# A change to a kernel

A Trainium2 kernel in Tile. Each change is traced through the code before it is run; then its result is given, and at the end why.

## The inputs

The reference program's inputs, by name, type and shape:

~~~text
x: float32 [3125, 256]
src: int32 [53125]
dst: int32 [53125]
edge_weight: float32 [53125]
L0_gnn_W0: float32 [128, 256]
L0_gnn_b0: float32 [128]
L0_gnn_W1: float32 [128, 128]
L0_gnn_b1: float32 [128]
L0_mix_wq: float32 [256, 256]
L0_mix_wk: float32 [256, 256]
L0_mix_wv: float32 [256, 256]
L0_mix_wo: float32 [256, 256]
L0_mix_bo: float32 [256]
L0_mix_ln_k_g: float32 [64]
L0_mix_ln_k_b: float32 [64]
L0_mix_ln_v_g: float32 [64]
L0_mix_ln_v_b: float32 [64]
L0_ffn_gate_w: float32 [256, 8]
L0_ffn_gate_b: float32 [8]
L0_ffn_w1: float32 [8, 256, 1024]
L0_ffn_b1: float32 [8, 1024]
L0_ffn_w2: float32 [8, 1024, 256]
L0_ffn_b2: float32 [8, 256]
~~~

## The kernel

This version passes the check below. Parts that the changes do not touch are left out, as marked.

~~~python
from contextlib import ExitStack
import concourse.bass as bass
import concourse.tile as tile
from concourse import mybir
from concourse.masks import make_identity
from concourse._compat import with_exitstack
FP = mybir.dt.float32
BF = mybir.dt.bfloat16
I32 = mybir.dt.int32
AF = mybir.ActivationFunctionType
ALU = mybir.AluOpType
AX = mybir.AxisListType
PSUM = bass.MemoryType.PSUM
P = 128
N = 3125
D = 256
HD = 128
NE = 53125
NT = 25
NP = NT * P
LAST = N - (NT - 1) * P
SW = 512
STRIPS = [(0, 4), (4, 4), (8, 4), (12, 4), (16, 4), (20, 3), (23, 2)]
EL = 125
EK = NE // EL
EW = 5
NWIN = EK // EW
DUMP = NP * NP
GR = 5
NG = N // GR
GC = 125
NC = NG // GC
SLOT = 128
# ... lines 34 to 39 stand in the diff
BIG = 4
LOW = 208
F = 1024
FC = F // P
XROWS = NEXP * CAP
AHEAD = 10
FILL = 3
EARLY_AT = 3
EARLY = 2
# ... lines 49 to 55 left out
def gps_layer(ctx: ExitStack, tc: tile.TileContext, a: dict, out: bass.AP):
# ... lines 57 to 60 left out
    adj_rows = adj[0 : NP * NP].rearrange("(c r) one -> c (r one)", r=NP)
    const = ctx.enter_context(tc.tile_pool(name="const", bufs=1))
    keep = ctx.enter_context(tc.tile_pool(name="keep", bufs=1))
    small = ctx.enter_context(tc.tile_pool(name="small", bufs=3))
    ps_acc = ctx.enter_context(tc.tile_pool(name="ps_acc", bufs=2, space=PSUM))
    ps_mm = ctx.enter_context(tc.tile_pool(name="ps_mm", bufs=2, space=PSUM))
    def acc(side):
        return ps_acc.tile([P, SW], FP, tag=f"acc{side % 2}", name=f"acc{side % 2}")
    mm_pools = [ps_mm]
    held = {}
    def mm():
        mm_pools.append(mm_pools.pop(0))
        return mm_pools[-1].tile([P, SW], FP, tag="mm", name="mm")
    ident = const.tile([P, P], FP)
# ... lines 75 to 88 stand in the diff
        t = small.tile([P, 4], FP, tag="nt", name="nt")[:, :nt]
        nc.vector.tensor_scalar(v, var, EPS, None, op0=ALU.add)
        nc.vector.tensor_scalar(h, v.bitcast(I32), 1, None, op0=ALU.arith_shift_right)
        nc.vector.tensor_scalar(
            dst.bitcast(I32), h, -1.0, float(0x5F3759DF), op0=ALU.mult, op1=ALU.add
        )
        for _ in range(3):
            nc.vector.scalar_tensor_tensor(t, dst, -0.5, dst, op0=ALU.mult, op1=ALU.mult)
            nc.vector.tensor_tensor(t, t, v, ALU.mult)
            nc.vector.scalar_tensor_tensor(dst, t, 1.5, dst, op0=ALU.add, op1=ALU.mult)
    def transposed(dst, src, nt):
        for d in range(2):
            pt = mm()
            for j in range(nt):
                nc.tensor.transpose(
                    pt[:, j * P : (j + 1) * P], src[:, j, d * P : (d + 1) * P], ident
                )
            nc.scalar.copy(dst[:, d, : nt * P], pt[:, : nt * P])
    def softmax(dst, src, nt, w):
        mx = small.tile([P, 4], FP, tag="mx", name="mx")
        nc.vector.tensor_reduce(mx[:, :nt], src, AX.X, ALU.max)
        nc.vector.tensor_tensor(
            dst, src, mx[:, :nt, None].to_broadcast([P, nt, w]), ALU.subtract
        )
        nc.scalar.activation(dst, dst, AF.Exp)
        sm = small.tile([P, 4], FP, tag="sm", name="sm")
        nc.vector.tensor_reduce(sm[:, :nt], dst, AX.X, ALU.add)
        nc.vector.reciprocal(sm[:, :nt], sm[:, :nt])
        nc.vector.tensor_tensor(
            dst, dst, sm[:, :nt, None].to_broadcast([P, nt, w]), ALU.mult
        )
    def general():
        with ExitStack() as ph:
            build = ph.enter_context(tc.tile_pool(name="g_build", bufs=1))
            wide = ph.enter_context(tc.tile_pool(name="g_wide", bufs=4))
            junk = ph.enter_context(tc.tile_pool(name="g_junk", bufs=2))
            win = ph.enter_context(tc.tile_pool(name="g_win", bufs=4))
            zero = build.tile([P, NP], FP)
            nc.vector.memset(zero, 0.0)
            def key_of(dst, t_src, t_dst):
                ri = build.tile([EL, EK], I32, tag="ri", name="ri")
                ci = build.tile([EL, EK], I32, tag="ci", name="ci")
                nc.sync.dma_start(ri, t_src)
                nc.sync.dma_start(ci, t_dst)
                rf = build.tile([EL, EK], FP, tag="rf", name="rf")
                cf = build.tile([EL, EK], FP, tag="cf", name="cf")
                nc.vector.tensor_copy(rf, ri)
                nc.vector.tensor_copy(cf, ci)
                nc.vector.scalar_tensor_tensor(
                    dst, cf, float(NP), rf, op0=ALU.mult, op1=ALU.add
                )
            key_f = build.tile([EL, EK], FP)
            key_of(key_f, a["src"], a["dst"])
            nc.sync.dma_start(keys.rearrange("(p k) -> p k", k=EK), key_f)
            key_c = build.tile([EL, EK], FP)
            key_of(key_c, a["src_c"], a["dst_c"])
            di = build.tile([EL, EK], I32)
            nc.gpsimd.iota(
                di.rearrange("p (w j) -> p w j", j=EW), pattern=[[0, NWIN], [EL, EW]],
                base=DUMP, channel_multiplier=1,
            )
            to_dump = build.tile([EL, EK], FP)
            nc.vector.tensor_copy(to_dump, di)
            nc.vector.tensor_sub(to_dump, to_dump, key_c)
            ei = build.tile([EL, EW * EL], I32)
            nc.gpsimd.iota(ei, pattern=[[1, EW * EL]], base=0, channel_multiplier=-1)
            later = build.tile([EL, EW * EL], BF)
            nc.vector.tensor_scalar(later, ei, 0.0, None, op0=ALU.is_gt)
            sums = build.tile([EL, EK], FP)
            idx = build.tile([EL, EK], I32)
            for t in range(NT):
                nc.gpsimd.dma_start(adj_rows[t * P : (t + 1) * P, :], zero)
            nc.gpsimd.dma_start(
                adj[NP * NP :].rearrange("(p f) one -> p (f one)", p=P), zero[:, :EW]
            )
            def window(w):
                kb = wide.tile([P, EW * EL], FP, tag="kb", name="kb")
                vb = wide.tile([P, EW * EL], FP, tag="vb", name="vb")
                nc.sync.dma_start(kb, rows_all(keys, w * EW * EL, EW * EL))
                nc.sync.dma_start(vb, rows_all(a["edge_weight"], w * EW * EL, EW * EL))
                seen = win.tile([EL, EW], FP, tag="seen", name="seen")
                for j in range(EW):
                    k = w * EW + j
                    key = key_c[:, k : k + 1]
                    n = (j + 1) * EL
                    jk = junk.tile([EL, EW * EL], FP, tag="jk", name="jk")
                    nc.vector.scalar_tensor_tensor(
                        jk[:, :n], kb[:EL, :n], key, vb[:EL, :n], op0=ALU.is_equal, op1=ALU.mult,
                        accum_out=sums[:, k : k + 1],
                    )
                    n = (EW - j) * EL
                    jb = junk.tile([EL, EW * EL], BF, tag="jb", name="jb")
                    nc.vector.scalar_tensor_tensor(
                        jb[:, :n], kb[:EL, j * EL :], key, later[:, :n], op0=ALU.is_equal,
                        op1=ALU.mult, accum_out=seen[:, j : j + 1],
                    )
                cols = slice(w * EW, (w + 1) * EW)
                nc.vector.scalar_tensor_tensor(
                    seen, seen, 0.0, to_dump[:, cols], op0=ALU.is_gt, op1=ALU.mult
                )
                nc.vector.tensor_add(idx[:, cols], seen, key_c[:, cols])
                for k in range(w * EW, (w + 1) * EW):
# ... lines 191 to 197 left out
                    if k > w * EW:
                        tc.declare_no_dep(
                            sc.ins, group=f"window{w}", reason="cells of a window are distinct"
# ... lines 201 to 205 left out
    def load_part(pool, s, q):
        t0, nt = STRIPS[s]
        c0, w = t0 * P, min(nt * P, N - t0 * P)
        at = pool.tile([P, CH, SW], FP, tag="at", name="at")
        r0, full = q * CH * P, min(CH, (N - q * CH * P) // P)
# ... lines 211 to 214 left out
        if full < CH:
            nc.sync.dma_start(at[:LAST, full, :w], adj_rows[r0 + full * P : N, c0 : c0 + w])
        return at
    def multiply(ps, stationary, s, c, a_rows):
        t0, nt = STRIPS[s]
        w = min(nt * P, N - t0 * P)
        k = P if c < NT - 1 else LAST
        for d in range(len(ps)):
            nc.tensor.matmul(
                ps[d][:, :w], stationary(c, d)[:k], a_rows[:k, :w],
                start=(c == 0), stop=(c == NT - 1),
            )
    def load_constants():
# ... lines 228 to 232 left out
        nc.sync.dma_start(b0, a["b0"].rearrange("(p one) -> p one", one=1))
# ... lines 234 to 242 left out
        for i, name in enumerate(("ln_k_g", "ln_v_g", "ln_k_b", "ln_v_b")):
# ... lines 244 to 256 left out
        tok = const.tile([P, NT], I32)
        nc.gpsimd.iota(tok, pattern=[[P, NT]], base=0, channel_multiplier=1)
        s_idx = const.tile([P, NT], I32)
# ... lines 260 to 263 left out
        key_base = const.tile([1, NEXP], FP)
        nc.vector.tensor_copy(key_base, ki)
        held.update(
            w0T=w0T, w1T=w1T, b0=b0, b1=b1, gate_b=gate_b, gate_c=gate_c, ones=ones, upto=upto,
            rev=rev, qi=qi, run=run, tok=tok, s_idx=s_idx, key_base=key_base, ln=ln,
        )
        def finish():
            pm = mm()
            for d in range(2):
# ... lines 273 to 283 stand in the diff
    def layer(net, runs):
        xa = keep.tile([P, NT, D], FP, tag="xa", name="xa")
# ... lines 286 to 295 stand in the diff
            mv = small.tile([P, 4, 2], FP, tag="mv", name="mv")[:, :nt, :]
            for j in range(nt):
                st = small.tile([P, 6], FP, tag="st", name="st")
                nc.vector.bn_stats(st, xa[:, t0 + j, :])
                nc.vector.bn_aggr(mv[:, j, :], st)
            rs = small.tile([P, 4], FP, tag="rs", name="rs")[:, :nt]
            nc.scalar.activation(rs, mv[:, :, 1], AF.Sqrt, bias=eps_t, scale=1.0)
            mid[s] = mv, rs
        def norm_b(s):
            t0, nt = STRIPS[s]
            mv, rs = mid[s]
            nc.vector.reciprocal(rs, rs)
            nmr = small.tile([P, 4], FP, tag="nmr0", name="nmr0")[:, :nt]
            nc.vector.scalar_tensor_tensor(
                nmr, mv[:, :, 0], -1.0, rs, op0=ALU.mult, op1=ALU.mult
            )
            for j in range(nt):
                nc.scalar.activation(
# ... lines 314 to 345 stand in the diff
            ti = find.tile([P, NG], I32)
            nc.gpsimd.iota(ti, pattern=[[GR, NG]], base=0, channel_multiplier=0)
            gi = find.tile([P, NC], I32)
            nc.gpsimd.iota(gi, pattern=[[GR * GC, NC]], base=0, channel_multiplier=GR)
            si = find.tile([P, P], I32)
            nc.gpsimd.iota(si, pattern=[[1, P]], base=0, channel_multiplier=0)
            thr = find.tile([P, NG], FP)
            nc.vector.tensor_copy(thr, ti)
            g_thr = build.tile([P, NC], FP)
# ... lines 355 to 372 stand in the diff
                nc.tensor.matmul(
                    p[:GC, : EK + 2], part[:, c * GC : (c + 1) * GC], tab, start=True, stop=True
                )
                nc.vector.scalar_tensor_tensor(
                    lt, p[:GC, :EK], g_thr[:GC, one], ones_f[:GC], op0=ALU.is_lt,
                    op1=ALU.mult, accum_out=start[:, one],
                )
                nc.vector.tensor_tensor(start[:, one], start[:, one], p[:GC, EK + 1 :][:, :1], ALU.add)
                nc.vector.tensor_scalar(
                    start_i[:, one], start[:, one], float(NE - SLOT), 0.0, op0=ALU.min, op1=ALU.max
                )
            sources, targets = (
# ... lines 385 to 391 stand in the diff
                ends = prep.tile([GC, 2, SLOT], I32, tag="ends", name="ends")
                for dst, of in (
                    (ends[:, 0, :], sources), (ends[:, 1, :], targets), (q[:, 3, :], weights)
                ):
                    nc.gpsimd.indirect_dma_start(
                        out=dst,
                        out_offset=None,
                        in_=of,
                        in_offset=bass.IndirectOffsetOnAxis(ap=start_i[:, c : c + 1], axis=0),
# ... lines 401 to 407 stand in the diff
                    cut[:, 0, :], ends[:, 0, :], 7, None, op0=ALU.arith_shift_right
                )
# ... lines 410 to 486 stand in the diff
                    p = ps_b.tile([P, SW], FP, tag="b", name="b") if j0 % 8 else acc(1)
                    for j in range(nj):
                        nc.tensor.matmul(
                            p[:GP, j * P : (j + 1) * P], lhs[:, j0 + j], rhs[:, j0 + j],
                            start=True, stop=True,
                        )
                    nc.scalar.copy(
# ... lines 494 to 499 stand in the diff
                nc.sync.dma_start(rows[:112], st[:112, :ng, :])
                nc.sync.dma_start(rows[112:GP], st[112:GP, :ng, :])
            def load_rows(s, c):
                at = first_a.tile([P, SW], FP, tag="a0", name="a0")
                k = P if c < NT - 1 else LAST
# ... lines 505 to 517 stand in the diff
            def take():
                s, c, rows = ready.pop(0)
# ... lines 520 to 540 stand in the diff
                    for _ in range(2):
                        ask()
                while len(ready) > 2 and ready[0][0] == 0:
                    take()
            sums[1] = [acc(1) for _ in range(2)]
            while todo:
                ask()
                take()
            while ready:
                take()
            total = mm()
            nc.tensor.matmul(total[:1, :NC], held["ones"][:GC, 0:1], matched, start=True, stop=True)
            found = build.tile([1, 1], FP)
            nc.vector.tensor_reduce(found, total[:1, :NC], AX.X, ALU.add)
            held["found"] = keep.tile([1, 1], FP, tag="found", name="all_found")
            nc.vector.tensor_scalar(held["found"], found, float(NE), None, op0=ALU.is_equal)
            ph.close()
            return sums
        sums = {}
        if runs:
            with tc.manual_schedule():
# ... lines 562 to 572 stand in the diff
        apool = parts.enter_context(tc.tile_pool(name="apool", bufs=5))
        held_h = parts.enter_context(ExitStack())
        hold = held_h.enter_context(tc.tile_pool(name="hold", bufs=1))
        hT = hold.tile([P, 2, NP], FP)
        nc.vector.memset(hT[:, :, N:], 0.0)
        def to_hT(s, ps):
            t0, nt = STRIPS[s]
            c0, w = t0 * P, min(nt * P, N - t0 * P)
            nc.vector.tensor_copy(hT[:, 0, c0 : c0 + w], ps[0][:, :w])
            nc.scalar.copy(hT[:, 1, c0 : c0 + w], ps[1][:, :w])
        if runs:
            to_hT(0, sums[0])
        w0T, w1T, b0, b1, gate_b, gate_c, ones = (
            held[x] for x in ("w0T", "w1T", "b0", "b1", "gate_b", "gate_c", "ones")
        )
        upto, rev, qi, run, tok, s_idx, key_base = (
            held[x] for x in ("upto", "rev", "qi", "run", "tok", "s_idx", "key_base")
        )
        ln = held["ln"]
        nc.vector.memset(run, 0.0)
        nc.vector.tensor_copy(run[:1, :], qi)
# ... lines 594 to 607 stand in the diff
        nc.vector.memset(kvT, 0.0)
        kvp = att_scope.enter_context(tc.tile_pool(name="kvp", bufs=2, side="right"))
        def spmm(s, stationary, n, between=lambda i: None, ps=None):
            first = AHEAD // CH if ps else 0
            ps = ps or [acc(s) for _ in range(n)]
            for q in range(first, NT // CH):
                at = load_part(apool, s, q)
                for i in range(CH):
                    multiply(ps, stationary, s, q * CH + i, at[:, i, :])
                between(s * (NT // CH) + q)
            return ps
        ps_kv = att_scope.enter_context(tc.tile_pool(name="ps_kv", bufs=1, space=PSUM))
        pk = [ps_kv.tile([P, P], FP, tag=f"kv{hp}", name=f"pk{hp}") for hp in range(2)]
        def kv_tile(t):
            pkv = mm()
            for d in range(2):
                nc.tensor.matmul(
                    pkv, xnT[:, d, t * P : (t + 1) * P], w_kv[:, d, :],
# ... lines 626 to 632 left out
            nc.vector.tensor_tensor(
                kv, p3, mean[:, :, None].to_broadcast([P, 8, 64]), ALU.subtract
# ... lines 635 to 641 left out
            nc.vector.tensor_tensor(kv, kv, rs[:, :, None].to_broadcast([P, 8, 64]), ALU.mult)
            k4 = kv.rearrange("p (i h) d -> p i h d", i=2)
            nc.vector.tensor_tensor(
                k4, k4, ln[:, 0:2, None, :].to_broadcast([P, 2, 4, 64]), ALU.mult
            )
            nc.vector.tensor_tensor(
                k4, k4, ln[:, 2:4, None, :].to_broadcast([P, 2, 4, 64]), ALU.add
            )
            n = P if t < NT - 1 else LAST
            for hp in range(2):
                nc.tensor.matmul(
                    pk[hp], kv[:n, 4 + 2 * hp : 6 + 2 * hp, :], kv[:n, 2 * hp : 2 * hp + 2, :],
                    start=(t == 0), stop=(t == NT - 1),
                )
        def mix_weights():
            for hp in range(2):
                for s in range(2):
                    r = slice(64 * s, 64 * s + 64)
                    nc.vector.tensor_scalar_mul(kvT[r, hp, r], pk[hp][r, r], 1.0 / N)
# ... lines 661 to 672 left out
        def mix_tiles(t0, nt):
            p = mm()
            for j in range(nt):
                for d in range(2):
                    nc.tensor.matmul(
                        p[:, j * D : (j + 1) * D],
                        xnT[:, d, (t0 + j) * P : (t0 + j + 1) * P], w_mix[:, d, :],
                        start=(d == 0), stop=(d == 1),
                    )
            x = xa[:, t0 : t0 + nt, :]
# ... lines 683 to 685 left out
            nc.vector.tensor_tensor(x, x, b_o[:, None, :].to_broadcast([P, nt, D]), ALU.add)
        steps = []
        for t in range(NT):
            steps.append(lambda t=t: kv_tile(t))
        steps += [mix_weights] + [None] * 2
        steps += [lambda t=t: mix_tiles(t, min(2, NT - t)) for t in range(0, NT, 2)]
# ... lines 692 to 694 left out
        for s, (t0, nt) in enumerate(STRIPS):
            c0, w = t0 * P, min(nt * P, N - t0 * P)
            if s or not runs:
                ps = spmm(
                    s, xn_block, 2, lambda i: beside(i - NT // CH - AHEAD // CH), sums.get(s)
# ... lines 700 to 709 left out
            nc.vector.tensor_copy(
                g[:, t0 : t0 + nt, :], pg[:, : nt * HD].rearrange("p (t d) -> p t d", d=HD)
            )
            if s == FILL:
                empty = hold.tile([P, XW], FP)
                nc.vector.tensor_scalar(
                    empty, hT[:, 0, (FILL + 1) * SW - XW : (FILL + 1) * SW], 0.0, 0.0, op0=ALU.is_lt, op1=ALU.mult
# ... lines 717 to 719 left out
                nc.gpsimd.dma_start(
                    xbuf[: n * P, :].rearrange("(p t) d -> p t d", p=P),
                    empty[:, None, :].to_broadcast([P, n, XW]),
                )
                nc.gpsimd.dma_start(xbuf[n * P :, :], empty[: XROWS - n * P, :])
        late = keep.tile([P, NT, D], FP, tag="xn", name="late")
        s0, h_hi = late[:, :, :HD], late[:, :, HD:]
        def padded(p, t0, nt, func, **how):
            w = min(nt * P, N - t0 * P)
# ... lines 729 to 733 left out
        for s, (t0, nt) in enumerate(STRIPS):
            (p,) = spmm(s, lambda c, d: g[:, c, :], 1, lambda i: beside(i + (len(STRIPS) - 1) * NT // CH - AHEAD // CH))
            zT = padded(p, t0, nt, AF.Identity, bias=b0, scale=1.0)
            pz = mm()
            for j in range(nt):
                nc.tensor.transpose(
                    pz[:, j * P : (j + 1) * P], zT[:, j * P : (j + 1) * P], ident
                )
            softmax(
                s0[:, t0 : t0 + nt, :], pz[:, : nt * P].rearrange("p (t d) -> p t d", d=HD), nt, HD
            )
            lo = zpool.tile([P, 4, HD], FP, tag="lo", name="lo")
            for j in range(0, nt, 2):
                m = min(2, nt - j)
                t = t0 + j
                pt = mm()
                for i in range(m):
                    for d in range(2):
                        nc.tensor.transpose(
                            pt[:, i * D + d * P : i * D + (d + 1) * P],
                            hT[:, d, (t + i) * P : (t + i + 1) * P], ident,
                        )
                h3 = pt[:, : m * D].rearrange("p (t d) -> p t d", d=D)
                nc.scalar.copy(h_hi[:, t : t + m, :], h3[:, :, HD:])
# ... lines 758 to 761 left out
            x = xa[:, t0 : t0 + nt, :HD]
            nc.vector.tensor_tensor(x, x, lo[:, :nt, :], ALU.add)
        att_scope.close()
        held_h.close()
        mm_pools.append(net.enter_context(tc.tile_pool(name="ps_m2", bufs=2, space=PSUM)))
        net.callback(mm_pools.remove, mm_pools[-1])
        wts_0 = net.enter_context(tc.tile_pool(name="wts_0", bufs=EARLY, side="right"))
        xe_0 = net.enter_context(tc.tile_pool(name="xe_0", bufs=EARLY, side="right"))
        fin = net.enter_context(tc.tile_pool(name="fin", bufs=4, side="right"))
        hm_0 = net.enter_context(tc.tile_pool(name="hm_0", bufs=EARLY, side="right"))
        xeT_0 = net.enter_context(tc.tile_pool(name="xeT_0", bufs=1, side="right"))
        normed = net.enter_context(tc.tile_pool(name="normed", bufs=2, side="right"))
        masks = net.enter_context(tc.tile_pool(name="masks", bufs=2, side="right"))
        ranked = net.enter_context(tc.tile_pool(name="ranked", bufs=1, side="right"))
# ... lines 776 to 786 left out
        def of_keep(tag):
            flat = keep.tile([P, NT, D], FP, tag=tag, name="w_" + tag).rearrange("p t d -> p (t d)")
# ... lines 789 to 795 left out
        def expert_weights(space, queue, e):
            one = bass.ds(e, 1)
            w1, w2, b1_e, b2_e = space
            queue.dma_start(w1[:, None], f_w1[:, one])
            queue.dma_start(w2[:, None], f_w2[:, one])
            queue.dma_start(b1_e[:, None], f_b1[:, one])
            queue.dma_start(b2_e[:, None], f_b2[one, :].partition_broadcast(P))
            return w1, w2, b1_e, b2_e
        def early_experts():
# ... lines 805 to 807 left out
            nc.vector.scalar_tensor_tensor(
                key, total[:1, :NEXP], 8.0, key_base, op0=ALU.mult, op1=ALU.add
# ... lines 810 to 815 left out
            nc.vector.tensor_scalar(num, num, -1.0, float(NEXP - 1), op0=ALU.mult, op1=ALU.add)
            row = ranked.tile([1, NEXP], I32, name="first_row")
            nc.vector.tensor_scalar(row, num, float(CAP), None, op0=ALU.mult)
# ... lines 819 to 824 left out
            early = []
            for r in range(EARLY):
                e = nc.gpsimd.value_load(num[0:1, r : r + 1], min_val=0, max_val=NEXP - 1)
                early.append(expert_weights(of_pool(wts_0), nc.gpsimd, e))
            gate = ranked.tile([1, NEXP], FP, name="gate_early")
            gate_ins = tc.keep_in_program_order(nc.gpsimd.dma_start(gate, xbuf[0:1, :NEXP]))
            with tc.issue_after(gate_ins.ins):
                for r in range(EARLY):
                    at = nc.gpsimd.value_load(
                        row[0:1, r : r + 1], min_val=0, max_val=(NEXP - 1) * CAP
# ... lines 835 to 839 left out
                    early[r] = early[r], xe, HALF, space_0
            return early, num, row, full, low
# ... lines 842 to 845 left out
        def turned(xe, slots, xeT, early):
            tiles = [(c, min(P, slots - c)) for c in range(0, slots, P)]
            xs = normed.tile([P, 2, D], FP, tag="xs", name="xs")
            for j, (c, n) in enumerate(tiles):
                norm = nc.vector.tensor_scalar(
                    xs[:n, j, :], xe[:n, j, :D], xe[:n, j, D : D + 1], xe[:n, j, D + 1 : D + 2],
                    op0=ALU.mult, op1=ALU.add,
                )
                if early:
                    tc.keep_in_program_order(norm)
            pt = mm()
            for d in range(2):
                for j, (c, n) in enumerate(tiles):
                    nc.tensor.transpose(
                        pt[:, d * HALF + c : d * HALF + c + n],
                        xs[:n, j, d * P : (d + 1) * P], ident[:n, :n],
                    )
            nc.scalar.copy(xeT[:, :, :slots], pt.rearrange("p (d s) -> p d s", d=2)[:, :, :slots])
# ... lines 864 to 874 left out
        def apart(group, ins):
            tc.declare_no_dep(ins.ins, group=group, reason="tokens have rows of their own")
            tc.add_to_no_dep_group(group, ins.ins)
        def outer(hm, xe, w2, b2_e, slots, group):
            for j, c in enumerate(range(0, slots, P)):
                n = min(P, slots - c)
                p = mm()
                for f in range(FC):
# ... lines 883 to 886 left out
                    if f == FC // 2 - 1:
                        yield
# ... lines 889 to 891 left out
                for i in range(3):
                    mk = masks.tile([P, D], I32, tag="mk", name="mk")[:n]
                    if i == 0:
                        nc.vector.tensor_scalar(mk, y, FMAX, None, op0=ALU.is_gt)
# ... lines 896 to 899 left out
                    nc.vector.copy_predicated(y, mk, lim[:n, i : i + 1].to_broadcast([n, D]))
                nc.vector.tensor_tensor(y, y, xe[:n, j, :D], ALU.add)
                sc = nc.gpsimd.indirect_dma_start(
# ... lines 903 to 908 left out
                    bounds_check=N - 1,
# ... lines 910 to 912 left out
                if c + P < slots:
                    yield
        def outer_end(*half):
            for _ in outer(*half):
                pass
        front = []
        def chain(group, halves):
            for (w1, w2, b1_e, b2_e), xe, slots, space in halves:
                xeT, hm = space()
                turned(xe, slots, xeT, group == "early")
                yield
                if front:
                    yield from outer(*front.pop())
                inner(xeT, hm, w1, b1_e, slots)
                front.append((hm, xe, w2, b2_e, slots, group))
                yield
# ... lines 929 to 934 left out
        strip = routing.enter_context(tc.tile_pool(name="strip", bufs=2, side="right"))
        rpool = routing.enter_context(tc.tile_pool(name="rpool", bufs=3, side="right"))
        def tail(s, p):
            t0, nt = STRIPS[s]
            tiles = slice(t0, t0 + nt)
# ... lines 940 to 943 left out
            def wide_(v):
                return v[:, :, None].to_broadcast([P, nt, NEXP])
            stats = small.tile([P, 4, 2, 6], FP, tag="stats", name="stats")
            for j in range(nt):
                nc.vector.bn_stats(stats[:, j, 0, :], xa[:, t0 + j, :HD])
            zT = padded(p, t0, nt, AF.Copy)
# ... lines 950 to 955 left out
            yield
            s1 = strip.tile([P, 4, HD], FP, tag="s1", name="s1")[:, :nt, :]
            nc.vector.tensor_tensor(
                s1, pz[:, : nt * HD].rearrange("p (t d) -> p t d", d=HD),
                b1[:, None, :].to_broadcast([P, nt, HD]), ALU.add,
# ... lines 961 to 971 left out
            tc.keep_in_program_order(nc.scalar.copy(x[:, :, :HD], xa[:, tiles, :HD]))
            nc.gpsimd.tensor_copy(rows[:, :, D + 3].bitcast(I32), tok[:, tiles])
            nc.vector.reciprocal(sm, sm)
            for j in range(nt):
                nc.vector.scalar_tensor_tensor(
                    s1[:, j, :], s1[:, j, :], sm[:, j : j + 1], h_hi[:, t0 + j, :],
                    op0=ALU.mult, op1=ALU.add,
                )
            nc.scalar.activation(s1, s1, AF.Tanh)
            nc.vector.tensor_tensor(x[:, :, HD:], xa[:, tiles, HD:], s1, ALU.add)
            xT = strip.tile([P, 2, SW], FP, tag="xT", name="xT")
            transposed(xT, x, nt)
            yield
# ... lines 985 to 991 left out
            yield
# ... lines 993 to 999 left out
            nc.vector.tensor_tensor(
                logit, pg[:, : nt * NEXP].rearrange("p (t e) -> p t e", e=NEXP), wide_(rs), ALU.mult
            )
            nc.vector.tensor_tensor(
                logit, logit, gate_b[:, None, :].to_broadcast([P, nt, NEXP]), ALU.add
# ... lines 1005 to 1009 left out
            nc.vector.tensor_tensor(oh, oh, rev[:, None, :].to_broadcast([P, nt, NEXP]), ALU.mult)
            first = st1("first")
            nc.vector.tensor_reduce(first, oh, AX.X, ALU.max)
            nc.vector.tensor_tensor(oh, oh, wide_(first), ALU.is_equal)
            pp = mm()[:, : nt * NEXP]
            p3 = pp.rearrange("p (t e) -> p t e", e=NEXP)
            nc.tensor.matmul(
                pp, ones, run[:, None, :].to_broadcast([P, nt, NEXP]), start=True, stop=False
            )
            for j in range(nt - 1):
                nc.tensor.matmul(
                    p3[:, j + 1 :, :], ones,
                    oh[:, j : j + 1, :].to_broadcast([P, nt - 1 - j, NEXP]), start=False, stop=False,
                )
            nc.tensor.matmul(pp, upto, oh, start=False, stop=True)
            yield
            nc.vector.tensor_copy(rows[:, :, D], rs)
            nc.vector.scalar_tensor_tensor(
                rows[:, :, D + 1], mv[:, :, 0], -1.0, rs, op0=ALU.mult, op1=ALU.mult
# ... lines 1029 to 1032 left out
            nc.vector.tensor_scalar(
                end, first, -float(CAP), float((NEXP + 1) * CAP), op0=ALU.mult, op1=ALU.add
            )
            took = st("took")
            nc.vector.tensor_tensor(took, oh, p3, ALU.mult)
            row = st1("row")
            nc.vector.tensor_reduce(row, took, AX.X, ALU.add)
            nc.vector.tensor_tensor(end, row, end, ALU.is_ge)
            nc.vector.scalar_tensor_tensor(
                s_idx[:, tiles], end, float(FAR), row, op0=ALU.mult, op1=ALU.add
# ... lines 1043 to 1048 left out
            for j in range(nt):
                t = t0 + j
                n = P if t < NT - 1 else LAST
# ... lines 1052 to 1060 left out
            full = min(nt, NT - 1 - t0)
            def base(at, src):
                w = tc.keep_in_program_order(nc.sync.dma_start(at, src))
                if s > EARLY_AT:
                    apart("early", w)
            base(
                out[t0 * P : (t0 + full) * P, :].rearrange("(t p) d -> p t d", p=P), x[:, :full, :]
            )
            if full < nt:
                base(out[(t0 + full) * P : N, :], x[:LAST, full, :])
        with tc.manual_schedule(engines={mybir.EngineType.PE}):
            behind = iter(())
            end = len(STRIPS) - 1
            for s in range(len(STRIPS)):
                at = (0, 2, 3, 4) if s < end else (0, 4)
                (p,) = spmm(
                    s, lambda c, d: s0[:, c, :], 1,
                    lambda i: next(behind, None) if i % (NT // CH) in at else None,
                )
                if s < end:
                    for _ in behind:
                        pass
                    behind = tail(s, p)
                if s == EARLY_AT + 1 and runs:
                    early, num, row, full, low = early_experts()
            last = tail(end, p)
            parts.close()
            wts = net.enter_context(tc.tile_pool(name="wts", bufs=2))
# ... lines 1089 to 1094 left out
            if runs:
                fetched = {r: weights(r) for r in (BIG, EARLY)}
# ... lines 1097 to 1105 left out
            else:
                fetched = {}
# ... lines 1108 to 1236 left out
~~~

## The check

Each version is built for the chip and then run in the instruction-level simulator with its race detector on. The run must end, and the outputs must be finite and agree with the reference within bounds. A version can fail by a data race, a semaphore race, a deadlock, NaN or inf, wrong values, a read of memory that it has not written, or a refusal by the build. The simulator fills memory that was never written with NaN and refuses most reads of bytes that still belong to an earlier tile. Tile gives a tile its slot at its first write; tiles of one tag take their slots in the order in which the code first writes them, while other ready work may be reordered; a deadlock over slots is found when the kernel is built.

## Change 1, to the kernel above

~~~diff
--- before.py
+++ after.py
@@ -34,6 +34,8 @@
 CA = NP // P
 GP = GR * CA
 GB = 16
+NORM = 5
+X_PIECES = [(0, 12), (12, NT)]
 NEXP = 8
 CAP = 489
 HALF = 2 * P
@@ -75,14 +77,14 @@
     make_identity(nc, ident)
     eps_t = const.tile([P, 1], FP)
     nc.vector.memset(eps_t, EPS)
-    def load_tiles(dst, src, t0, t1):
+    def load_tiles(queue, dst, src, t0, t1):
         full = min(t1, NT - 1)
         if full > t0:
-            nc.scalar.dma_start(
+            queue.dma_start(
                 dst[:, t0:full, :], src[t0 * P : full * P, :].rearrange("(t p) d -> p t d", p=P)
             )
         if t1 == NT:
-            nc.scalar.dma_start(dst[:LAST, NT - 1, :], src[(NT - 1) * P : N, :])
+            queue.dma_start(dst[:LAST, NT - 1, :], src[(NT - 1) * P : N, :])
     def inv_sqrt(dst, var, nt):
         v = small.tile([P, 4], FP, tag="nv", name="nv")[:, :nt]
         h = small.tile([P, 4], I32, tag="nh", name="nh")[:, :nt]
@@ -273,11 +275,12 @@
                 nc.tensor.matmul(
                     pm[:, :NEXP], ones, gate_w[:, d, :], start=(d == 0), stop=(d == 1)
                 )
+            yield
             nc.vector.scalar_tensor_tensor(
                 gate_c, pm[:, None, :NEXP].to_broadcast([P, 2, NEXP]), -1.0 / D, gate_w,
                 op0=ALU.mult, op1=ALU.add,
             )
-        return finish
+        return finish()
     def network(runs):
         with ExitStack() as net:
             layer(net, runs)
@@ -286,10 +289,10 @@
         xn = keep.tile([P, NT, D], FP, tag="xn", name="xn")
         def xn_block(c, d):
             return xn[:, c, d * P : (d + 1) * P]
-        def load_x():
-            nc.vector.memset(xa[:, NT - 1, :], 0.0)
-            for t0, t1 in ((0, 4), (4, 12), (12, NT)):
-                load_tiles(xa, a["x"], t0, t1)
+        def load_x(queue, t0, t1):
+            if t1 == NT:
+                nc.vector.memset(xa[:, NT - 1, :], 0.0)
+            load_tiles(queue, xa, a["x"], t0, t1)
         mid = {}
         def norm_a(s):
             t0, nt = STRIPS[s]
@@ -314,32 +317,37 @@
                     xn[:, t0 + j, :], xa[:, t0 + j, :], AF.Identity, bias=nmr[:, j : j + 1],
                     scale=rs[:, j : j + 1],
                 )
+        def norm_c(s):
+            t0, nt = STRIPS[s]
             mid[s] = [mm() for d in range(2)]
             for d, pt in enumerate(mid[s]):
                 for j in range(nt):
                     nc.tensor.transpose(
                         pt[:, j * P : (j + 1) * P], xn[:, t0 + j, d * P : (d + 1) * P], ident
                     )
-        def norm_c(s):
+        def norm_d(s):
             t0, nt = STRIPS[s]
             for d, pt in enumerate(mid.pop(s)):
                 nc.scalar.copy(xnT[:, d, t0 * P : (t0 + nt) * P], pt[:, : nt * P])
         att_scope = net.enter_context(ExitStack())
         xt_pool = att_scope.enter_context(tc.tile_pool(name="xt_pool", bufs=1, side="right"))
         xnT = xt_pool.tile([P, 2, NP], FP)
+        w_kv = xt_pool.tile([P, 2, 2 * D], FP)
+        def load_w_kv():
+            nc.gpsimd.dma_start(w_kv, a["wkv"].rearrange("(c p) n -> p c n", p=P))
         def from_runs():
             ph = net.enter_context(ExitStack())
             build = ph.enter_context(tc.tile_pool(name="build", bufs=1))
             prep = ph.enter_context(tc.tile_pool(name="prep", bufs=2))
             ps_b = ph.enter_context(tc.tile_pool(name="ps_b", bufs=2, space=PSUM))
+            seek = ph.enter_context(tc.tile_pool(name="seek", bufs=1))
             early = ExitStack()
             find = early.enter_context(tc.tile_pool(name="find", bufs=1))
             tab_i = find.tile([EL, EK + 1], I32)
-            tab = find.tile([EL, EK + 2], FP)
+            tab = seek.tile([EL, EK + 2], FP)
             nc.vector.memset(tab_i[:, EK:], 1 << 30)
             nc.sync.dma_start(tab_i[:, :EK], a["dst"])
             nc.scalar.dma_start(tab_i[: EL - 1, EK:], a["dst"][1:, 0:1])
-            load_x()
             finish = load_constants()
             fi = find.tile([P, 1], I32)
             nc.gpsimd.iota(fi, pattern=[[0, 1]], base=0, channel_multiplier=EK)
@@ -355,18 +363,23 @@
             nc.vector.tensor_copy(g_thr, gi)
             steps_f = build.tile([P, P], FP)
             nc.vector.tensor_copy(steps_f, si)
-            ones_f = find.tile([P, EK], FP)
+            steps_w = build.tile([P, P, 2], BF)
+            nc.scalar.copy(steps_w, steps_f[:, :, None].to_broadcast([P, P, 2]))
+            ones_f = seek.tile([P, EK], FP)
             nc.vector.memset(ones_f, 1.0)
             nc.vector.tensor_copy(tab[:, EK + 1 :], fi[:EL])
             nc.vector.tensor_copy(tab[:, : EK + 1], tab_i)
-            part = find.tile([EL, NG], FP)
-            nc.vector.tensor_scalar(part, thr[:EL], tab[:, EK : EK + 1], None, op0=ALU.is_le)
-            nc.vector.scalar_tensor_tensor(
-                part, thr[:EL], tab[:, 0:1], part, op0=ALU.is_gt, op1=ALU.mult
-            )
+            part = seek.tile([EL, NG], FP)
+            for g in (slice(0, GC), slice(GC, NG)):
+                nc.vector.tensor_scalar(
+                    part[:, g], thr[:EL, g], tab[:, EK : EK + 1], None, op0=ALU.is_le
+                )
+                nc.vector.scalar_tensor_tensor(
+                    part[:, g], thr[:EL, g], tab[:, 0:1], part[:, g], op0=ALU.is_gt, op1=ALU.mult
+                )
             start = build.tile([GC, NC], FP)
             start_i = build.tile([GC, NC], I32)
-            lt = find.tile([GC, EK], FP)
+            lt = seek.tile([GC, EK], FP)
             def search(c):
                 one = slice(c, c + 1)
                 p = mm()
@@ -385,7 +398,8 @@
                 a[x].rearrange("p (k one) -> (p k) one", one=1) for x in ("src", "dst")
             )
             weights = a["edge_weight"].rearrange("(e one) -> e one", one=1)
-            edge = build.tile([P, 4, NG], FP)
+            edge = build.tile([P, 2, NG], FP)
+            edge_h = build.tile([P, 2, NG + NG % 2], BF)
             matched = build.tile([GC, NC], FP)
             def gather(c):
                 q = prep.tile([GC, 4, SLOT], FP, tag="q", name="q")
@@ -401,7 +415,7 @@
                     )
                 return q, ends
             turned_c = set()
-            def turn(c, q, ends):
+            def turn_ends(c, q, ends):
                 turned_c.add(c)
                 cut = prep.tile([GC, 2, SLOT], I32, tag="cut", name="cut")
                 nc.vector.tensor_scalar(
@@ -410,77 +424,109 @@
                 nc.vector.tensor_scalar(
                     cut[:, 1, :], ends[:, 0, :], 127, None, op0=ALU.bitwise_and
                 )
+                nc.vector.tensor_copy(q[:, 1:3, :], cut)
                 nc.vector.tensor_tensor(
                     q[:, 0, :], ends[:, 1, :], g_thr[:GC, c : c + 1].to_broadcast([GC, SLOT]),
                     ALU.subtract,
                 )
-                nc.vector.tensor_copy(q[:, 1:3, :], cut)
+            def turn_some(c, q, dst, *which):
                 pt = mm()
-                for i in range(4):
+                for i, of in enumerate(which):
                     nc.tensor.transpose(
-                        pt[:, i * GC : (i + 1) * GC], q[:, i, :], ident[:GC, :GC]
+                        pt[:, i * GC : (i + 1) * GC], q[:, of, :], ident[:GC, :GC]
                     )
                 nc.scalar.copy(
-                    edge[:, :, c * GC : (c + 1) * GC],
-                    pt[:, : 4 * GC].rearrange("p (i g) -> p i g", g=GC),
-                )
+                    dst[:, :, c * GC : (c + 1) * GC],
+                    pt[:, : 2 * GC].rearrange("p (i g) -> p i g", g=GC),
+                )
+            def count(c, q):
                 hit = prep.tile([GC, SLOT], FP, tag="hit", name="hit")
                 nc.vector.tensor_scalar(hit, q[:, 0, :], float(GR) - 0.5, None, op0=ALU.is_lt)
                 nc.vector.scalar_tensor_tensor(
                     hit, q[:, 0, :], -0.5, hit, op0=ALU.is_gt, op1=ALU.mult,
                     accum_out=matched[:, c : c + 1],
                 )
+            def turn(c, q, ends):
+                turn_ends(c, q, ends)
+                turn_some(c, q, edge_h, 1, 2)
+                turn_some(c, q, edge, 0, 3)
+                count(c, q)
+            early.close()
             fetched = []
-            for c in range(NC):
+            for c in range(2):
                 search(c)
-                if c < 2:
-                    fetched.append(gather(c))
-                if c == 1:
-                    norm_a(0)
-            early.close()
-            norm_b(0)
-            norm_a(1)
-            norm_c(0)
-            norm_b(1)
-            norm_c(1)
+                fetched.append(gather(c))
+                if c == 0:
+                    load_x(nc.gpsimd, *X_PIECES[0])
+            load_x(nc.gpsimd, *X_PIECES[1])
+            turn_ends(0, *fetched[0])
+            turn_some(0, fetched[0][0], edge_h, 1, 2)
+            turn_some(0, fetched[0][0], edge, 0, 3)
             sel = ph.enter_context(tc.tile_pool(name="sel", bufs=3))
+            spread = ph.enter_context(tc.tile_pool(name="spread", bufs=2))
             pre = ph.enter_context(tc.tile_pool(name="pre", bufs=2))
-            stage = ph.enter_context(tc.tile_pool(name="stage", bufs=2))
-            first_a = ph.enter_context(tc.tile_pool(name="first_a", bufs=6))
+            wide = ph.enter_context(tc.tile_pool(name="wide", bufs=2))
+            stage = ph.enter_context(tc.tile_pool(name="stage", bufs=3))
+            first_a = ph.enter_context(tc.tile_pool(name="first_a", bufs=8))
             ps_0 = [acc(0) for _ in range(2)]
-            some = {}
-            def selections(g0):
-                ng = min(3 * GB, NG - g0)
-                row, blk, _, val = (edge[:, i, g0 : g0 + ng, None] for i in range(4))
+            some, made = {}, {}
+            last = NG // GB
+            def selections(b, nb):
+                g0 = b * GB
+                ng = min(nb * GB, NG - g0)
+                row, val = (edge[:, i, g0 : g0 + ng, None] for i in range(2))
                 in_row = pre.tile([P, 3 * GB, GR], FP, tag="in_row", name="in_row")[:, :ng]
                 nc.vector.tensor_tensor(
                     in_row, steps_f[:, None, :GR].to_broadcast([P, ng, GR]),
                     row.to_broadcast([P, ng, GR]), ALU.is_equal,
                 )
-                in_blk = pre.tile([P, 3 * GB, CA], FP, tag="in_blk", name="in_blk")[:, :ng]
+                in_blk = pre.tile([P, 3 * GB, CA], BF, tag="in_blk", name="in_blk")[:, :ng]
                 nc.vector.tensor_tensor(
                     in_blk, steps_f[:, None, :CA].to_broadcast([P, ng, CA]),
-                    blk.to_broadcast([P, ng, CA]), ALU.is_equal,
+                    edge_h[:, 0, g0 : g0 + ng, None].to_broadcast([P, ng, CA]), ALU.is_equal,
                 )
                 nc.vector.tensor_tensor(in_row, in_row, val.to_broadcast([P, ng, GR]), ALU.mult)
-                return in_row, in_blk
-            def batch(b):
+                for i in range(nb):
+                    one = slice(i * GB, min((i + 1) * GB, ng))
+                    some[b + i] = in_row[:, one], in_blk[:, one]
+            def prepare(b):
                 g0 = b * GB
                 ng = min(GB, NG - g0)
-                if b % 3 == 0:
-                    some[0] = selections(g0)
-                o = b % 3 * GB
-                in_row, in_blk = (x[:, o : o + ng] for x in some[0])
+                cells = wide.tile([P, GB // 2, P, 2], BF, tag="cells", name="cells")
+                m = max(1, ng // 2)
+                k = ng // m
+                nc.vector.tensor_tensor(
+                    cells[:, :m, :, :k], steps_w[:, None, :, :k].to_broadcast([P, m, P, k]),
+                    edge_h[:, 1, g0 : g0 + ng].rearrange("p (i j) -> p i j", j=k)[
+                        :, :, None, :
+                    ].to_broadcast([P, m, P, k]),
+                    ALU.is_equal,
+                )
+                if b not in some:
+                    selections(b, {0: 1, 1: 2}.get(b, 3) if b < last else 1)
+                in_row, in_blk = some.pop(b)
                 lhs = sel.tile([P, GB, GR, CA], FP, tag="lhs", name="lhs")[:, :ng]
                 nc.vector.tensor_tensor(
                     lhs, in_row[:, :, :, None].to_broadcast([P, ng, GR, CA]),
                     in_blk[:, :, None, :].to_broadcast([P, ng, GR, CA]), ALU.mult,
                 )
-                rhs = sel.tile([P, GB, P], FP, tag="rhs", name="rhs")[:, :ng]
-                nc.vector.tensor_tensor(
-                    rhs, steps_f[:, None, :].to_broadcast([P, ng, P]),
-                    edge[:, 2, g0 : g0 + ng, None].to_broadcast([P, ng, P]), ALU.is_equal,
-                )
+                made[b] = lhs, cells
+            def widen(b):
+                lhs, cells = made[b]
+                ng = lhs.shape[1]
+                rhs = spread.tile([P, GB, P], FP, tag="rhs", name="rhs")[:, :ng]
+                if ng == 1:
+                    nc.scalar.copy(rhs[:, 0], cells[:, 0, :, 0])
+                else:
+                    nc.scalar.copy(
+                        rhs.rearrange("p (i j) c -> p i j c", j=2),
+                        cells.rearrange("p i c j -> p i j c"),
+                    )
+                made[b] = lhs, rhs
+            def batch(b):
+                g0 = b * GB
+                ng = min(GB, NG - g0)
+                lhs, rhs = made.pop(b)
                 st = stage.tile([P, GB, P], FP, tag="st", name="st_rows")
                 for j0 in range(0, ng, 4):
                     nj = min(4, ng - j0)
@@ -494,6 +540,8 @@
                         st[:GP, j0 : j0 + nj, :],
                         p[:GP, : nj * P].rearrange("p (g b) -> p g b", b=P),
                     )
+                    if j0 == 0 and b < last:
+                        widen(b + 1)
                 rows = adj[g0 * GP * P : (g0 + ng) * GP * P, :].rearrange(
                     "(g p b) one -> p g (b one)", p=GP, b=P
                 )
@@ -505,13 +553,16 @@
                 c0 = STRIPS[s][0] * P
                 nc.sync.dma_start(at[:k], adj_rows[c * P : c * P + k, c0 : c0 + SW])
                 return at
-            turn(0, *fetched[0])
-            fetched.append(gather(2))
             todo = [(0, c) for c in range(NT)]
             todo[NT - 3 : NT - 3] = [(1, c) for c in range(AHEAD)]
             ready = []
             sums = {0: ps_0}
-            last = NG // GB
+            prepare(0)
+            widen(0)
+            count(0, fetched[0][0])
+            for c in range(2, NC):
+                search(c)
+            fetched.append(gather(2))
             def ask():
                 s, c = todo.pop(0)
                 ready.append((s, c, load_rows(s, c)))
@@ -520,21 +571,26 @@
                 multiply(sums[s], xn_block, s, c, rows)
             for b in range(last + 1):
                 c = (min(NG, (b + 5) * GB) - 1) // GC
-                s = 2 + b // 3
-                more = s < len(STRIPS)
-                if b % 3 == 0 and more:
-                    norm_a(s)
-                if b % 3 == 1 and c not in turned_c:
+                s, step = (b - 1) // NORM, b % NORM
+                if c not in turned_c:
                     turn(c, *fetched[c])
                     if c + 2 < NC:
                         fetched.append(gather(c + 2))
-                if b % 3 == 2 and more:
+                if step == 1 and s < len(STRIPS):
+                    norm_a(s)
+                if step == 3 and s < len(STRIPS):
+                    norm_b(s)
+                if step == 0 and 0 < b and s < len(STRIPS):
                     norm_c(s)
+                if b in (21, 23):
+                    next(finish, None)
+                if b == 24:
+                    load_w_kv()
+                if b < last:
+                    prepare(b + 1)
                 batch(b)
-                if b % 3 == 1 and more:
-                    norm_b(s)
-                if b == 18:
-                    finish()
+                if step == 0 and 0 < b and s < len(STRIPS):
+                    norm_d(s)
                 while todo[0][0] == 0 and (todo[0][1] + 1) * P <= (b - 1) * GB * GR:
                     ask()
                 if todo[0][0] == 1 and b > last - 2:
@@ -562,11 +618,13 @@
                 sums = from_runs()
         else:
             general()
-            load_x()
+            load_w_kv()
+            load_x(nc.scalar, 0, NT)
             for s in range(len(STRIPS)):
                 norm_a(s)
                 norm_b(s)
                 norm_c(s)
+                norm_d(s)
         gnn = net.enter_context(ExitStack())
         zpool = gnn.enter_context(tc.tile_pool(name="zpool", bufs=2))
         parts = gnn.enter_context(ExitStack())
@@ -594,14 +652,12 @@
         g_pool = att_scope.enter_context(tc.tile_pool(name="g_pool", bufs=1, side="right"))
         g = g_pool.tile([P, NT, HD], FP)
         att = att_scope.enter_context(tc.tile_pool(name="att", bufs=1, side="right"))
-        w_kv = att.tile([P, 2, 2 * D], FP)
         w_q = att.tile([P, 2, D], FP)
         w_o = att.tile([P, 2, D], FP)
         b_o = att.tile([P, D], FP)
         kvT = att.tile([P, 2, P], FP)
         kvo = att.tile([P, 2, D], FP)
         w_mix = att.tile([P, 2, D], FP)
-        nc.gpsimd.dma_start(w_kv, a["wkv"].rearrange("(c p) n -> p c n", p=P))
         nc.gpsimd.dma_start(w_q, a["wq"].rearrange("(c p) n -> p c n", p=P))
         nc.gpsimd.dma_start(w_o, a["woT"].rearrange("(c p) n -> p c n", p=P))
         nc.gpsimd.dma_start(b_o, rows_all(a["bo"], 0, D))
~~~

### Trace

1. Hunks in order.
- Constants `NORM = 5`, `X_PIECES`.
- `load_tiles` and `load_x` take a queue and a range; the memset of `xa[:, 24]` goes with the piece ending at `NT`.
- `finish` becomes a generator, yielding with `pm` (tag `mm`) open.
- Transposes move to `norm_c`, copies to `norm_d`; `w_kv` moves to `xt_pool`.
- New pool `seek` holds `tab`, `ones_f`, `part`, `lt`; `find` closes earlier.
- New `steps_w` [128,128,2] bf16, `edge` [128,2,625] fp32, `edge_h` [128,2,626] bf16.
- `turn` splits into `turn_ends`, `turn_some`, `count`.
- New pools `spread`, `wide`; `stage` 3, `first_a` 8; `prepare`, `widen`, `batch`.
- Main loop retimed; the `general` path gains `load_w_kv`, `norm_d`.

2. Pools. `seek` opens before `find`, so `early.close()` closes the newest pool. After it `search` reads `part`, `tab`, `g_thr`, `ones_f`, `lt`, `start`: `seek` or `build` only. The last printed reads of `find` tiles (`fi`, `tab_i`, `ti`, `thr`, `gi`, `si`) precede the close.

3. Tag `mm`, two slots. `norm_c(s)` takes both, at b = 5, 10, …, 35. What allocates `mm` before `norm_d`? Only `prepare(b+1)` and `batch(b)` lie between, and `batch` uses `ps_b` or `acc(1)`. `next(finish)` runs at 21 and 23, steps 1 and 3, so never there. `pm` is held from 21 to 23. Turns: c = ((b+5)·16−1)//125 gives c=1 at b=3 (127), c=2 at b=11 (255), c=3 at b=19 (383), c=4 at b=27 (511). Trips 21 to 23 hold only `norm_a(4)` and `norm_b(4)`, which no longer call `mm()`. Each `turn_some` reads its `pt` at once. No slot cycle forms.

4. Does `gate_c` get written? The second `next` at b=23 runs the `scalar_tensor_tensor` and returns the default `None`. The `general` path does not drive the generator: it takes `gate_c` from `held`.

5. Norm order. Strip s: `norm_a` at b=5s+1, `norm_b` at 5s+3, `norm_c`/`norm_d` at 5s+5, where s=(b−1)//5 still gives s (b=5→0, b=35→6). At b=36, s=7 is excluded. With `last` = 625//16 = 39 all seven strips finish. `xa` is traced loaded before b=0, memset ahead of the `:LAST` DMA.

6. Is `xn[c]` written before `take` reads it? Chunk c is asked when (c+1)·128 ≤ (b−1)·80 and taken once two more are ready. Chunk 0: asked b=3, chunk 2 asked b=6, so taken at 6; `norm_b(0)` at 3. Chunk 4: chunk 6 needs 896 ≤ (b−1)·80, b=13; written at 8. Chunk 8: 1408, b=19; written at 13. Chunk 12: 1920, b=25; written 18. Chunk 16: 2432, b=32; written 23. Chunk 20 is asked at b=35, written 28. Chunks 23, 24 are written at 33 and taken after the loop. Every read follows its write.

7. `first_a`, tag `a0`. Chunk 21 needs 2816, b=37; `ready` is then [20, 21]. Trips 38 and 39 ask two side-1 chunks each and take 20, then 21, leaving four side-1 tiles; the peak is six, below 8 slots.

8. `fetched` and `prep` (2 slots). `gather(0)`, `gather(1)` fill both. `gather(2)` is now traced after `turn_ends(0)`, both `turn_some(0)` and `count(0)`, the last reader of `q` 0, and after `search(2..4)` write `start_i`. Then `turn(1)` at b=3 precedes `gather(3)`, `turn(2)` at b=11 precedes `gather(4)`. `turn_ends` adds 0 to `turned_c`, so b=0..2 turn nothing. `matched` columns 0 to 4 all get a `count`.

9. `selections` coverage. `prepare(0)`: nb=1; `prepare(1)`: nb=2; then 3, 6, …, 36 with nb=3; `prepare(39)`: nb=1, g0=624, ng=1. Reads against turns:
- `prepare(6)` at trip 5: groups to 143, c=1 turned at 3.
- `prepare(12)` at 11: to 239. `prepare(15)` at 14: to 287, c=2 turned at 11.
- `prepare(21)` at 20: to 383, c=3 turned at 19.
- `prepare(30)` at 29: to 527, c=4 turned at 27.
The `cells` read only spans batch b+1, inside these ranges. Column 625 of `edge_h` is never written; the highest read is `624:625`.

10. Values. Old `edge` rows were q0 row, q1 block, q2 column, q3 weight. Now `edge_h` gets (1, 2) and `edge` gets (0, 3): `row, val` are `edge[:,0]`, `edge[:,1]`, the block is `edge_h[:,0]`, the column `edge_h[:,1]`. Block ≤ 24 and column ≤ 127 are exact in bf16, as are `steps_w` and the 0/1 results. `pt[:, :250]` is fully written by two transposes of 125 columns. For ng=16: m=8, k=2, `cells[p,i,c,j]` = (c == col[2i+j]); `widen` writes `rhs[p,2i+j,c]` from it, the old `rhs`. Batches 0..38 all have ng=16 (39·16=624). Batch 39 has m=1, k=1 and writes `cells[:,0,:,0]`; the `ng == 1` branch reads exactly that.

11. Slots of `cells`, `rhs`, `lhs`, `pre`. `cells(b+1)` is written at trip b and read by `widen(b+1)` inside `batch(b)`; its slot came from `cells(b−1)`, read a trip earlier. `rhs(b+1)` takes the slot of `rhs(b−1)`, whose matmuls are traced in `batch(b−1)`. `lhs` has two live of three. An `in_row` tile is last read by the `prepare` before the next `selections`. Each wait points backward in trace order. `widen(b+1)` finds `made[b+1]` because `prepare(b+1)` ran first; `batch(39)` skips it.

12. Operands. Each new pattern has partition dim 0 plus at most three free dims, with broadcasts only on inputs. The new ScalarE copies write SBUF, so the 4-byte write rule of the Trainium skill, PSUM — Partial Sum Buffer, does not bind; PSUM is read as fp32. Matmul operands `lhs`, `rhs` stay fp32, and `accum_out` targets are fp32. bf16 starts are element aligned. The `x` loads on GpSimd are plain fp32 copies with 1 KiB runs, 1536 descriptors each. New VectorE two-input instructions start both inputs at partition 0.

13. SBUF per partition during the loop, in bytes. `xa`+`xn` 51200; `xnT` 25600; `w_kv` 4096; `seek` 1708+1700+2500+1700 = 7608; `build` about 5000+2504+512+512+100 ≈ 8650; `prep` 2×(2048+1024+1024+512) = 9216; `sel` 3×8000 = 24000; `spread` 16384; `pre` 2×(960+2400) = 6720; `wide` 8192; `stage` 24576; `first_a` 16384. Sum ≈ 202630, 197.9 KiB. The Trainium skill, SBUF — State Buffer, gives about 208 KiB usable, leaving about 10 KiB for `const` and `small`. Visible there: `ident` 512, `ones`, `upto` about 1 KiB, `w0T`/`w1T` about 1.5 KiB, `ln` about 1 KiB, `small` more than 1.5 KiB. Their exact shapes are left out, so the total cannot be closed; the estimate is above 203 KiB. PSUM stays 4+2+2 = 8 banks.

14. `w_kv` is loaded at b=24, or after `general()`, both traced before `kv_tile` reads it, and `xt_pool` lives in `att_scope`.

15. Weighing. No certain fault appears in the printed lines. The open risk is the SBUF margin (a build refusal). The riskiest new access is the partial `cells` tile of batch 39, closed by `nc.scalar.copy(rhs[:, 0], cells[:, 0, :, 0])`. The version is expected to pass.

Verdict before the run: it passes the check (chance of passing: 70 in 100).

### Result

The version passed the check.

## Why change 1 passed

A near version deadlocked:

~~~text
DeadlockException: Deadlock detected!
Tile mm_1224 (needed by I-1225, InstMatmult from kernel.py::275) is waiting for a slot of tag 'mm' (without tag= or offset=, a tile's tag is its name) of pool 'ps_mm' (bufs=2); all of that tag's slots are held by mm_1214, mm_1215.
If the tiles on a line above must be live at the same time, raise bufs= for their tag or give some of them another tag.
  line 1289, in kernel: with tile.TileContext(nc) as tc:
~~~

From that version to this one:

~~~diff
--- before.py
+++ after.py
@@ -583,5 +583,5 @@
                 if step == 0 and 0 < b and s < len(STRIPS):
                     norm_c(s)
-                if b in (20, 22):
+                if b in (21, 23):
                     next(finish, None)
                 if b == 24:
~~~

The tightest place is tag `mm` of `ps_mm`, which has `bufs=2`. After the change two holders are live across other code: `norm_c(s)` takes both slots (`mid[s] = [mm() for d in range(2)]`) and only `norm_d(s)`, after `batch(b)`, reads them; `finish` takes one slot as `pm` and keeps it over its `yield`.

`norm_c` runs where `step == 0 and 0 < b`, at b = 5, 10, …, 35. The line `if b in (21, 23)` starts `finish` on step 1 and ends it on step 3. By then `norm_d(3)` at b = 20 has freed both slots, the nearest turns are at 19 and 27, and `norm_a(4)`, `norm_b(4)` call no `mm()`.

The near version has `if b in (20, 22)`. At b = 20, `norm_c(3)` is traced just before the first `next(finish, None)`, so `pm` is a third live tile. The message shows this: mm_1224, needed by the matmul I-1225, waits while mm_1214 and mm_1215, the two tiles of `norm_c(3)`, hold both slots; the eight numbers between 1215 and 1224 match its eight transposes. Their readers in `norm_d(3)` come after `batch(20)`, whose matmuls likely stand behind I-1225 under `tc.manual_schedule()`. The rule, from the message and the code: no more tiles of a tag live at once than `bufs`. That build gave no program; the passing version on a chip is not run.

The trace in hindsight. The forecast was right, by the real cause. Step 3 decided it: it placed `norm_c` at b = 5 to 35 and `next(finish)` on steps 1 and 3, outside that window.

Step 7 is false in "the peak is six": trip 38 takes both chunk 20 and chunk 21, trip 39 leaves four tiles in `ready`, and the `ask()` after the loop makes five. Step 11 is false in "read a trip earlier": `cells(b−1)` is read by `widen(b−1)` inside `batch(b−2)`, two trips earlier. Step 12 is false in "1536 descriptors each": the second piece adds a DMA of 53 rows, 1589 in all.

Step 13 rested on left-out lines. The pass settles the SBUF margin; it does not show that the `general` path ran. Step 15 named the `cells` tile as riskiest; the near run points to the `mm` slots.

To carry over. When a change holds a PSUM tile across a `yield` or splits a writer from its reader, list by loop trip every allocation of that tag between write and last read, and compare the live count with `bufs`.
